# A change to a kernel

A Trainium2 kernel in Tile. Each change is traced through the code before it is run; then its result is given, and at the end why.

## The inputs

From the reference program:

~~~python
kernel_name = 'mk_cond_resid_d4_seqx_r2_0e01d8'
~~~

The reference program's inputs, by name, type and shape:

~~~text
x: float32 [128, 128, 512]
itok_B_0_7: int32 [128]
condB_deltat: float32 [128]
itok_B_0_63: int32 [128]
itok_B_0_8: int32 [128]
L0_cond_weight: float32 [8, 512, 512]
L0_cond_bias: float32 [8, 512]
L1_cond_amplitudes: float32 [64]
L1_cond_frequencies: float32 [64]
L2_cond_W: float32 [64, 512, 512]
L2_cond_b: float32 [64, 512]
L3_cond_W1: float32 [10, 512, 128]
L3_cond_b1: float32 [10, 128]
L3_cond_W2: float32 [10, 128, 512]
L3_cond_b2: float32 [10, 512]
L3_cond_gamma: float32 [10, 512]
L3_cond_beta: float32 [10, 512]
~~~

## The kernel

This version passes the check below.

~~~python
import math
from contextlib import ExitStack
import concourse.bass as bass
import concourse.tile as tile
from concourse import mybir
from concourse.bass import ds
from concourse.masks import make_identity
from concourse._compat import with_exitstack
F32 = mybir.dt.float32
F32R = mybir.dt.float32r
I32 = mybir.dt.int32
AF = mybir.ActivationFunctionType
ALU = mybir.AluOpType
ENG = mybir.EngineType
PSUM = bass.MemoryType.PSUM
P = 128
NB = 128
H = 512
C = 4
F = 64
LW = 2 * H + 1
NSUB = 8
NCAT = 64
NL = 10
LN_EPS = 1e-5
IN_RANGE = "the ids are clamped on the chip, and a slot is a rank among the samples"
@with_exitstack
def kernel_body(
    ctx: ExitStack,
    tc: tile.TileContext,
    xT: bass.AP,
    ids: bass.AP,
    times: bass.AP,
    w0: bass.AP,
    b0: bass.AP,
    w2: bass.AP,
    b2: bass.AP,
    lw_in: bass.AP,
    c2: bass.AP,
    gamma: bass.AP,
    beta: bass.AP,
    out: bass.AP,
):
    nc = tc.nc
    const = ctx.enter_context(tc.tile_pool(name="const", bufs=1))
    dram = ctx.enter_context(tc.tile_pool(name="dram", bufs=1, space=bass.MemoryType.DRAM))
    wraw = ctx.enter_context(tc.tile_pool(name="wraw", bufs=3))
    xin = ctx.enter_context(tc.tile_pool(name="xin", bufs=1))
    ident = const.tile([P, P], F32, name="ident")
    mhalf = const.tile([P, 1], F32, name="mhalf")
    m1T = const.tile([P, NB], F32, name="m1T")
    ccT = const.tile([P, NB, C], F32, name="ccT")
    slot = const.tile([5, NB], I32, name="slot")
    idk = const.tile([NB, 5], I32, name="idk")
    w0s = const.tile([P, NSUB * C * 2 * H], F32R, name="w0s")
    lw = const.tile([P, LW], F32, name="lw")
    gd = const.tile([P, 2, H], F32, name="gd")
    rows_d = dram.tile([NB, H], F32, name="rows_d")
    cs_d = dram.tile([NB, 3, F], F32, name="cs_d")
    gd_d = dram.tile([NL, 2, H], F32, name="gd_d")
    tops = (NB - 1, NSUB - 1, NCAT - 1, NL - 1, 1)
    def diag(w, k, eng=nc.gpsimd):
        blk = bass.AP(tensor=w.tensor, offset=w.offset + 2 * k * P, ap=[list(w.ap[0]), [H + P, 2], [1, P]])
        idn = bass.AP(tensor=ident.tensor, offset=ident.offset, ap=[list(ident.ap[0]), [0, 2], [1, P]])
        eng.tensor_tensor(blk, blk, idn, ALU.add)
    S = [dict() for _ in range(NB + 1)]
    def val_of(j, i, eng):
        return nc.values_load(
            slot[j : j + 1, i : i + 1],
            engines=[eng],
            min_val=0,
            max_val=tops[j],
            skip_runtime_bounds_check_because=IN_RANGE,
        )
    def load_x(i):
        S[i]["x"] = xin.tile([P, C, P], F32, name="x", bufs=2)
        b = val_of(0, i, ENG.SP)
        nc.sync.dma_start(out=S[i]["x"], in_=xT[ds(b, 1)].rearrange("o p c t -> p (o c) t"))
    def load_cs(i):
        S[i]["cs"] = xin.tile([P, 3, F], F32, name="cs", bufs=2)
        nc.sync.dma_start(out=S[i]["cs"], in_=cs_d[i : i + 1].to_broadcast([P, 3, F]))
    def load_w2(i, k):
        w = wraw.tile([P, 2, H], F32, name="w")
        if k == 0:
            S[i]["cat"] = val_of(2, i, ENG.SP)
        nc.sync.dma_start(out=w, in_=w2[ds(S[i]["cat"], 1), k].rearrange("o p c h -> p (o c) h"))
        S[i]["w", k] = w
    def load_row(i):
        S[i]["row"] = xin.tile([P, H], F32, name="row")
        nc.sync.dma_start(out=S[i]["row"], in_=rows_d[i : i + 1].to_broadcast([P, H]))
    def load_b0(i):
        S[i]["b0"] = xin.tile([P, H], F32, name="b0")
        b = val_of(1, i, ENG.SP)
        nc.sync.dma_start(out=S[i]["b0"], in_=b0[ds(b, 1)].to_broadcast([P, H]))
    def turn_sin(i):
        d = S[i]
        d["xs"] = xin.tile([P, C, P], F32, name="xs")
        sn = d["cs"][:, 1:3, :].rearrange("p t f -> p (t f)")
        nc.gpsimd.tensor_tensor(d["xs"], d["x"], bcast(sn, C), ALU.mult)
    def turn_cos(i):
        d = S[i]
        xv = d["x"].rearrange("p c (t f) -> p (c t) f", t=2)
        nc.gpsimd.tensor_tensor(xv, xv, bcast(d["cs"][:, 0, :], 2 * C), ALU.mult)
    def bcast(a, n):
        return bass.AP(tensor=a.tensor, offset=a.offset, ap=[list(a.ap[0]), [0, n], list(a.ap[-1])])
    def turn_sum(i):
        d = S[i]
        xs = d["xs"]
        swp = bass.AP(tensor=xs.tensor, offset=xs.offset + F, ap=[list(xs.ap[0]), [P, C], [-F, 2], [1, F]])
        xv = d["x"].rearrange("p c (t f) -> p c t f", t=2)
        nc.vector.tensor_tensor(xv, xv, swp, ALU.add)
    def xsplit_h(i):
        d = S[i]
        d["xth"] = xin.tile([P, C, P], F32R, name="xth")
        nc.scalar.copy(d["xth"], d["x"])
    def xsplit_l(i):
        d = S[i]
        d["xtl"] = xin.tile([P, C, P], F32R, name="xtl")
        nc.vector.tensor_tensor(d["xtl"], d["x"], d["xth"].bitcast(F32), ALU.subtract)
    lrow = [lw[0:NL, j * H : (j + 1) * H] for j in range(2)]
    NQ = 2 * NSUB
    RING = 7
    WARM, WARM_Q = 11, 11
    with tc.tile_pool(name="pro", bufs=1) as pro, tc.tile_pool(
        name="prop", bufs=1, space=PSUM
    ) as prop, tc.manual_schedule():
        raws = {}
        def ring():
            return pro.tile([P, 2, H], F32, name="w0raw", bufs=RING)
        def w0_load(q):
            raws[q] = ring()
            nc.sync.dma_start(out=raws[q], in_=w0[q // 2, q % 2])
        def w0_part(q):
            return w0s[:, ds(q * 4 * H, 4 * H)].rearrange("p (c t h) -> p c t h", c=2, t=2)
        def w0_high(q):
            diag(raws[q], q % 2, nc.gpsimd if 8 <= q < 13 else nc.vector)
            nc.scalar.copy(w0_part(q)[:, :, 0, :], raws[q])
        def w0_low(q):
            raw, dst = raws.pop(q), w0_part(q)
            eng = nc.gpsimd if q == 4 else nc.vector
            eng.tensor_tensor(dst[:, :, 1, :], raw, dst[:, :, 0, :].bitcast(F32), ALU.subtract)
        idt = pro.tile([NB, 3 + NB], I32, name="idt")
        nc.sync.dma_start(out=idt, in_=ids)
        daf = pro.tile([NB, 1 + 2 * F], F32, name="daf")
        nc.scalar.dma_start(out=daf, in_=times)
        dtc, amp, freq = daf[:, 0:1], daf[:, 1 : 1 + F], daf[:, 1 + F :]
        for q in range(RING):
            w0_load(q)
        iot = pro.tile([P, NB], F32, name="iot")
        nc.gpsimd.iota(iot, [[1, NB]], base=0, channel_multiplier=0, allow_small_or_imprecise_dtypes=True)
        val = pro.tile([NB, 5], F32, name="val")
        nc.gpsimd.iota(val[:, 0:1], [[0, 1]], base=0, channel_multiplier=1, allow_small_or_imprecise_dtypes=True)
        nc.gpsimd.memset(mhalf, -0.5)
        make_identity(nc, ident)
        dtb = pro.tile([NB, F], F32, name="dtb")
        nc.vector.tensor_scalar(dtb, iot[:, 0:F], 0.0, dtc, ALU.mult, ALU.add)
        pw = pro.tile([NB, F], F32, name="pw")
        nc.gpsimd.tensor_tensor(pw, amp, dtb, ALU.pow)
        krow = pro.tile([P, NB], F32, name="krow")
        nc.vector.tensor_scalar(krow, idt[:, 3:], 0, NL - 1, ALU.max, ALU.min)
        nc.vector.scalar_tensor_tensor(krow, krow, float(NB), iot, ALU.mult, ALU.add)
        for j in range(3):
            nc.vector.tensor_scalar(val[:, j + 1 : j + 2], idt[:, j : j + 1], 0, tops[j + 1], ALU.max, ALU.min)
        kcol = pro.tile([NB, 2], F32, name="kcol")
        nc.vector.tensor_scalar(kcol[:, 1:2], val[:, 3:4], float(NB), None, ALU.mult)
        nc.vector.tensor_tensor(kcol[:, 0:1], kcol[:, 1:2], val[:, 0:1], ALU.add)
        cnt = pro.tile([NB, 2], F32, name="cnt")
        for j in range(2):
            less = pro.tile([NB, NB], F32, name="less", bufs=2)
            nc.vector.tensor_scalar(less, krow, kcol[:, j : j + 1], None, ALU.is_lt)
            nc.vector.tensor_reduce(cnt[:, j : j + 1], less, mybir.AxisListType.X, ALU.add)
        hot = pro.tile([NB, NB], F32, name="hot")
        nc.vector.tensor_scalar(hot, iot, cnt[:, 0:1], None, ALU.is_equal)
        nc.vector.tensor_tensor(val[:, 4:5], cnt[:, 0:1], cnt[:, 1:2], ALU.is_equal)
        sp = prop.tile([5, NB], F32, name="sp")
        nc.tensor.matmul(sp, lhsT=val, rhs=hot, start=True, stop=True)
        cp = prop.tile([NB, 5], F32, name="cp")
        nc.tensor.matmul(cp, lhsT=hot, rhs=val, start=True, stop=True)
        ang = pro.tile([NB, F], F32, name="ang")
        kk = pro.tile([NB, F], F32, name="kk")
        red = pro.tile([NB, F], F32, name="red")
        nred = pro.tile([NB, 2, F], F32, name="nred")
        sn = pro.tile([NB, 2, F], F32, name="sn")
        t3 = pro.tile([NB, 3, F], F32, name="t3")
        m1 = pro.tile([NB, 2, F], F32, name="m1")
        csl = pro.tile([NB, 3 * F], F32, name="csl")
        def angles():
            nc.vector.tensor_scalar(ang, freq, dtc, None, ALU.mult)
            magic = 12582912.0
            nc.vector.tensor_scalar(kk, ang, 1.0 / (2.0 * math.pi), magic, ALU.mult, ALU.add)
            nc.vector.tensor_scalar(kk, kk, magic, None, ALU.subtract)
            nc.vector.scalar_tensor_tensor(red, kk, -6.28125, ang, ALU.mult, ALU.add)
            nc.vector.scalar_tensor_tensor(red, kk, -(2.0 * math.pi - 6.28125), red, ALU.mult, ALU.add)
            pim = 3.1415925
            nc.vector.tensor_scalar(red, red, pim, -pim, ALU.min, ALU.max)
            nc.vector.tensor_scalar(nred[:, 0, :], red, -1.0, None, ALU.mult)
            nc.vector.tensor_tensor(nred[:, 0, :], red, nred[:, 0, :], ALU.max)
            nc.vector.tensor_scalar(nred[:, 1, :], nred[:, 0, :], -1.0, math.pi / 2.0, ALU.mult, ALU.add)
        def tables():
            nc.vector.tensor_tensor(t3[:, 1, :], sn[:, 0, :], pw, ALU.mult)
            nc.vector.tensor_tensor(t3[:, 0, :], sn[:, 1, :], pw, ALU.mult)
            nc.vector.tensor_scalar(t3[:, 2, :], t3[:, 1, :], -1.0, None, ALU.mult)
            nc.vector.tensor_scalar(t3[:, 0, :], t3[:, 0, :], 1.0, None, ALU.add)
            nc.vector.tensor_tensor(m1[:, 0, :], t3[:, 0, :], t3[:, 1, :], ALU.subtract)
            nc.vector.tensor_tensor(m1[:, 1, :], t3[:, 0, :], t3[:, 1, :], ALU.add)
        def tables_by_slot():
            rt = prop.tile([P, 3 * F + NB], F32, name="rt")
            cst, mst = rt[:, 0 : 3 * F], rt[:, 3 * F :]
            nc.tensor.matmul(cst, lhsT=hot, rhs=t3.rearrange("p t f -> p (t f)"), start=True, stop=True)
            nc.tensor.matmul(mst, lhsT=m1.rearrange("p t f -> p (t f)"), rhs=hot, start=True, stop=True)
            nc.scalar.copy(csl, cst)
            nc.sync.dma_start(out=cs_d.rearrange("b t f -> b (t f)"), in_=csl)
            nc.scalar.copy(m1T, mst)
        w0_high(0)
        w0_high(1)
        nc.vector.tensor_copy(slot, sp)
        nc.vector.tensor_copy(idk, cp)
        for q in range(NQ):
            if q < 10:
                w0_high(q + 2)
            w0_low(q)
            if 10 <= q < NQ - 2:
                w0_high(q + 2)
            if q + RING < NQ:
                w0_load(q + RING)
            if q == 0:
                angles()
            if q == 2:
                nc.scalar.activation(sn[:, 0, :], red, AF.Sin)
                nc.scalar.activation(sn[:, 1, :], nred[:, 1, :], AF.Sin)
                for j, src in enumerate((beta, c2)):
                    nc.sync.dma_start(out=lrow[j], in_=src)
                nc.sync.dma_start(out=gd_d[:, 0, :], in_=gamma)
            if q == 3:
                tables()
            if q == 4:
                tables_by_slot()
                load_x(0)
                nc.gpsimd.tensor_tensor(lrow[0], lrow[0], lrow[1], ALU.subtract)
            if q == 6:
                load_cs(0)
                nc.sync.dma_start(out=gd_d[:, 1, :], in_=lrow[0])
                load_cs(1)
            if q == 8:
                load_w2(0, 0)
                load_b0(0)
                load_w2(0, 1)
                load_x(1)
            if q == 10:
                for j, (src, k) in enumerate(((b2, 2), (c2, 3))):
                    nc.gpsimd.indirect_dma_start(
                        gd[:, j, :], None, src, bass.IndirectOffsetOnAxis(ap=idk[:, k : k + 1], axis=0)
                    )
                turn_sin(0)
                turn_cos(0)
                nc.gpsimd.tensor_tensor(gd[:, 0, :], gd[:, 0, :], gd[:, 1, :], ALU.add)
                nc.sync.dma_start(out=rows_d, in_=gd[:, 0, :])
                load_row(0)
                turn_sin(1)
                turn_cos(1)
            if q == 11:
                turn_sum(0)
                xsplit_h(0)
            if q == 13:
                xsplit_l(0)
        warm = prop.tile([P, H], F32, name="warm")
        for n in range(WARM):
            nc.tensor.matmul(
                warm, lhsT=w0s[:, ds(WARM_Q * 4 * H, P)], rhs=w0s[:, ds(WARM_Q * 4 * H + H, H)], start=True, stop=True
            )
    act = ctx.enter_context(tc.tile_pool(name="act", bufs=1))
    psum = ctx.enter_context(tc.tile_pool(name="psum", bufs=1, space=PSUM))
    def c2_columns(i):
        tp = psum.tile([P, C, P], F32, name="pt")
        for c in range(C):
            nc.tensor.transpose(tp[:, c, :], gd[:, 1, c * P : (c + 1) * P], ident)
        nc.scalar.mul(ccT.rearrange("p b c -> p c b"), tp, -1.0)
    def load_lw(i):
        d = S[i]
        d["lang"] = val_of(3, i, ENG.SP)
        d["chg"] = val_of(4, i, ENG.SP)
        nc.sync.dma_start(
            out=lw,
            in_=lw_in[ds(d["lang"], 1)].rearrange("o p h -> p (o h)"),
            cond=d["chg"] > 0,
            cond_hint=None if i == 0 else False,
        )
    def load_gd(i):
        d = S[i]
        nc.sync.dma_start(
            out=gd,
            in_=gd_d[ds(d["lang"], 1)].to_broadcast([P, 2, H]),
            cond=d["chg"] > 0,
            cond_hint=None if i == 0 else False,
        )
    def wsplit_h(i, c):
        d = S[i]
        d["wh", c] = act.tile([P, H], F32R, name="wh", bufs=6)
        nc.scalar.copy(d["wh", c], d["w", c // 2][:, c % 2, :])
    def wsplit_l(i, c):
        d = S[i]
        d["wl", c] = act.tile([P, H], F32R, name="wl", bufs=4)
        eng = nc.gpsimd if c == 3 else nc.vector
        eng.tensor_tensor(d["wl", c], d["w", c // 2][:, c % 2, :], d["wh", c].bitcast(F32), ALU.subtract)
    def l0_reg(i):
        S[i]["sub"] = val_of(1, i, ENG.PE)
    def l0(i, lo, hi):
        d = S[i]
        if lo == 0:
            d["p0"] = psum.tile([P, H], F32, name="p0")
        for n in range(lo, hi):
            c, k = divmod(n, 3)
            xa = d["xtl" if k == 2 else "xth"]
            off = (2 * c + (1 if k == 1 else 0)) * H
            nc.tensor.matmul(
                d["p0"],
                lhsT=xa[:, c, :],
                rhs=w0s[:, ds(d["sub"] * (C * 2 * H) + off, H)],
                start=(n == 0),
                stop=(n == 11),
            )
    def x2(i):
        d = S[i]
        d["x2"] = act.tile([P, H], F32, name="x2")
        nc.vector.scalar_tensor_tensor(d["x2"], d["b0"], m1T[:, i : i + 1], d["p0"], ALU.mult, ALU.add)
    def t2(i):
        d = S[i]
        d["pr"] = psum.tile([P, C, P], F32, name="pr")
        for c in range(C):
            nc.tensor.transpose(d["pr"][:, c, :], d["x2"][:, c * P : (c + 1) * P], ident)
    def x2_row(i):
        x2 = S[i]["x2"]
        nc.gpsimd.tensor_tensor(x2, x2, S[i]["row"], ALU.add)
    def x2_h(i):
        d = S[i]
        d["xh"] = act.tile([P, C, P], F32R, name="xh")
        nc.scalar.copy(d["xh"], d["pr"])
    def x2_l(i):
        d = S[i]
        d["xl"] = act.tile([P, C, P], F32R, name="xl")
        nc.vector.tensor_tensor(d["xl"], d["pr"], d["xh"].bitcast(F32), ALU.subtract)
    L2_ORDER = []
    for pair in (0, 1):
        for c in (2 * pair, 2 * pair + 1):
            L2_ORDER += [("xh", "wh", c), ("xh", "wl", c)]
        for c in (2 * pair, 2 * pair + 1):
            L2_ORDER += [("xl", "wh", c)]
    def l2(i):
        d = S[i]
        d["p2"] = psum.tile([P, H], F32, name="p2")
        for n, (xa, wa, c) in enumerate(L2_ORDER):
            nc.tensor.matmul(d["p2"], lhsT=d[xa][:, c, :], rhs=d[wa, c], start=(n == 0), stop=(n == 11))
    def usum(i):
        d = S[i]
        d["u"] = act.tile([P, H], F32, name="u", bufs=3)
        nc.vector.tensor_tensor(d["u"], d["p2"], d["x2"], ALU.add)
    def vrow_of(i):
        u = S[i]["u"]
        nc.gpsimd.tensor_tensor(u, u, gd[:, 1, :], ALU.add)
    def t3(i):
        d = S[i]
        d["pt"] = psum.tile([P, C, P], F32, name="pt")
        for c in range(C):
            nc.tensor.transpose(d["pt"][:, c, :], d["u"][:, c * P : (c + 1) * P], ident)
    def u_t(i):
        d = S[i]
        d["uT"] = act.tile([P, C, P + 1], F32, name="uT")
        nc.scalar.copy(d["uT"][:, :, 0:P], d["pt"])
        nc.gpsimd.tensor_copy(d["uT"][:, :, P], ccT[:, i, :])
    def h1(i):
        d = S[i]
        d["ph"] = psum.tile([P, P + 1], F32, name="ph")
        for c in range(C):
            nc.tensor.matmul(
                d["ph"], lhsT=lw[:, c * P : (c + 1) * P], rhs=d["uT"][:, c, :], start=(c == 0), stop=(c == C - 1)
            )
    def hbias(i):
        d = S[i]
        d["hb"] = act.tile([P, 1], F32, name="hb")
        nc.vector.tensor_tensor(d["hb"], d["ph"][:, P : P + 1], lw[:, 2 * H : 2 * H + 1], ALU.add)
    def relu(i):
        d = S[i]
        d["h"] = act.tile([P, P], F32, name="h")
        nc.scalar.activation(d["h"], d["ph"][:, 0:P], AF.Relu, bias=d["hb"])
    def h2(i):
        d = S[i]
        d["py"] = psum.tile([P, H], F32, name="py", bufs=2)
        nc.tensor.matmul(d["py"], lhsT=d["h"], rhs=lw[:, H : 2 * H], start=True, stop=True)
    def ysum(i):
        d = S[i]
        d["y"] = act.tile([P, H], F32, name="y")
        sm = act.tile([P, 1], F32, name="sm")
        nc.vector.scalar_tensor_tensor(d["y"], d["py"], 0.0, d["u"], ALU.add, ALU.add, accum_out=sm)
        d["nm"] = act.tile([P, 1], F32, name="nm")
        nc.vector.tensor_scalar(d["nm"], sm, -1.0 / H, None, ALU.mult)
    def square(i):
        d = S[i]
        d["vs"] = act.tile([P, 1], F32, name="vs")
        nc.scalar.activation(d["py"], d["y"], AF.Square, bias=d["nm"], accum_out=d["vs"])
    def rstd(i):
        d = S[i]
        va = act.tile([P, 1], F32, name="va")
        nc.gpsimd.tensor_scalar(va, d["vs"], 1.0 / H, LN_EPS, ALU.mult, ALU.add)
        d["rs"] = act.tile([P, 1], F32, name="rs")
        nc.gpsimd.tensor_tensor(d["rs"], va, mhalf, ALU.pow)
    def scaled(i):
        d = S[i]
        d["o"] = act.tile([P, H], F32, name="o")
        nc.vector.scalar_tensor_tensor(d["o"], d["y"], d["nm"], gd[:, 0, :], ALU.add, ALU.mult)
    def final(i):
        d = S[i]
        nc.vector.scalar_tensor_tensor(d["o"], d["o"], d["rs"], d["u"], ALU.mult, ALU.add)
    def store(i):
        b = val_of(0, i, ENG.SP)
        nc.sync.dma_start(out=out[ds(b, 1)].rearrange("o p h -> (o p) h"), in_=S[i]["o"])
    OPS = {
        "cs": (load_cs, 2), "x": (load_x, 2), "w2.0": (load_w2, 1, 0), "w2.1": (load_w2, 1, 1),
        "b0": (load_b0, 1), "row": (load_row, 0), "lw": (load_lw, -2), "gd": (load_gd, -2), "store": (store, -3),
        "sin0": (turn_sin, 1), "cos0": (turn_cos, 1), "sin": (turn_sin, 2), "cos": (turn_cos, 2), "sum": (turn_sum, 1), "xth": (xsplit_h, 1), "xtl": (xsplit_l, 0),
        "reg": (l0_reg, 1), "l0.a": (l0, 0, 0, 2), "l0.b": (l0, 0, 2, 12), "x2": (x2, 0),
        "t2": (t2, -1), "xh": (x2_h, -1), "xl": (x2_l, -1), "x2row": (x2_row, -1),
        "wh0": (wsplit_h, 0, 0), "wh1": (wsplit_h, 0, 1), "wh2": (wsplit_h, 0, 2), "wh3": (wsplit_h, 0, 3),
        "wl0": (wsplit_l, 0, 0), "wl1": (wsplit_l, 0, 1), "wl2": (wsplit_l, 0, 2), "wl3": (wsplit_l, -1, 3),
        "l2": (l2, -1), "u": (usum, -1), "t3": (t3, -1),
        "uT": (u_t, -2), "h1": (h1, -2), "hb": (hbias, -2), "relu": (relu, -2),
        "h2": (h2, -3), "y": (ysum, -3), "sq": (square, -3), "o": (scaled, -3), "v": (vrow_of, -3),
        "rs": (rstd, -3), "fin": (final, -3), "ccT": (c2_columns, -1),
    }
    STEP = (
        "t2 cs uT xtl x xh l0.a h2 lw xl wl3 w2.0 x2row row wh0 wh1 l2 y sq o v rs gd wh2 wl0 sum sin cos u wh3 "
        "fin store wl1 w2.1 l0.b xth x2 b0 h1 hb relu wl2 reg t3"
    )
    ORDER = {
        0: "l0.a l0.b wh0 wh1 wl0 wl1 w2.0 wh2 wh3 x2 sum cs x wl2 w2.1 b0 xth reg",
        1: STEP.replace("t2 cs", "t2 ccT").replace("x2row", "x2row sin0 cos0 cs"),
        NB: "t2 uT xh h2 lw xl wl3 x2row l2 y sq o h1 hb relu v rs gd u t3 fin store",
        NB + 1: "uT h2 lw h1 y hb relu sq o v rs gd fin store",
        NB + 2: "h2 y sq o v rs fin store",
    }
    with tc.manual_schedule():
        l0_reg(0)
        for a in range(NB + 3):
            for name in ORDER.get(a, STEP).split():
                f, k, *args = OPS[name]
                if 0 <= a + k < NB:
                    f(a + k, *args)
            if a >= 3:
                S[a - 3].clear()
def kernel(**inputs):
    import numpy as _np
    import concourse.bacc as _bacc
    import concourse.tile as _tile
    from concourse import mybir as _mybir
    from concourse.bass_utils import run_bass_kernel_spmd as _run
    def parts(a):
        n, k, m = a.shape
        return a.reshape(n, k // P, P, m).transpose(0, 2, 1, 3)
    def halves(a):
        n, k, m = a.shape
        return a.reshape(n, 2, 2, P, m).transpose(0, 1, 3, 2, 4)
    g = {k: _np.asarray(v) for k, v in inputs.items()}
    ids = [g[k] for k in ("itok_B_0_7", "itok_B_0_63", "itok_B_0_8")]
    by_sample = [g["L1_cond_amplitudes"], g["L1_cond_frequencies"]]
    even_first = g["x"].reshape(NB, F, 2, H).transpose(0, 3, 2, 1).reshape(NB, H, P)
    data = {
        "xT": parts(even_first),
        "ids": _np.concatenate([_np.stack(ids, axis=1), _np.broadcast_to(ids[2], (NB, NB))], axis=1),
        "times": _np.concatenate(
            [g["condB_deltat"][:, None]] + [_np.broadcast_to(a, (NB, F)) for a in by_sample], axis=1
        ),
        "w0": halves(g["L0_cond_weight"].transpose(0, 2, 1)),
        "b0": g["L0_cond_bias"],
        "w2": halves(g["L2_cond_W"]),
        "b2": g["L2_cond_b"],
        "lw_in": _np.concatenate(
            [parts(g["L3_cond_W1"]).reshape(NL, P, H), g["L3_cond_W2"], g["L3_cond_b1"][:, :, None]], axis=2
        ),
        "c2": g["L3_cond_b2"],
        "gamma": g["L3_cond_gamma"],
        "beta": g["L3_cond_beta"],
    }
    nc = _bacc.Bacc("TRN2", target_bir_lowering=False, num_devices=1)
    arrays, args = {}, []
    for name, a in data.items():
        a = _np.ascontiguousarray(a)
        arrays[f"in_{name}_dram"] = a
        args.append(
            nc.dram_tensor(f"in_{name}_dram", a.shape, _mybir.dt.from_np(a.dtype), kind="ExternalInput").ap()
        )
    args.append(nc.dram_tensor("out_0_dram", (NB, P, H), F32, kind="ExternalOutput").ap())
    with _tile.TileContext(nc) as tc:
        kernel_body(tc, *args)
    r = _run(nc, [arrays], core_ids=[0])
    return r.results[0]["out_0_dram"].reshape(NB, 2, F, H).transpose(0, 2, 1, 3).reshape(NB, P, H)
~~~

## The check

Each version is built for the chip and then run in the instruction-level simulator with its race detector on. The run must end, and the outputs must be finite and agree with the reference within bounds. A version can fail by a data race, a semaphore race, a deadlock, NaN or inf, wrong values, a read of memory that it has not written, or a refusal by the build. The simulator fills memory that was never written with NaN and refuses most reads of bytes that still belong to an earlier tile. Tile gives a tile its slot at its first write; tiles of one tag take their slots in the order in which the code first writes them, while other ready work may be reordered; a deadlock over slots is found when the kernel is built. The race detector takes semaphore waits and drains, with what follows from them, as order. Queue order serves between TensorE's matmuls and transposes, except in the row-tile case below; on another engine it does not order a compute instruction's write after an earlier compute instruction's read, whatever the distance. It also counts as data races, when nothing orders them, two engines on one PSUM bank and 32-partition quadrant, reads included; two matmuls from different row tiles of one tiling mode into one bank and quadrant; and two Pool instructions in which different Q7 cores both read or both write the same 16 partitions, the cores being counted from each operand's start partition. A wait on an engine's compute instruction covers its earlier compute instructions. Most reads of SBUF or PSUM bytes last written under another tensor's name are refused, padding included.

## Change 1, to the kernel above

~~~diff
--- before.py
+++ after.py
@@ -120,7 +120,7 @@
     lrow = [lw[0:NL, j * H : (j + 1) * H] for j in range(2)]
     NQ = 2 * NSUB
     RING = 7
-    WARM, WARM_Q = 11, 11
+    WARM, WARM_Q = 10, 12
     with tc.tile_pool(name="pro", bufs=1) as pro, tc.tile_pool(
         name="prop", bufs=1, space=PSUM
     ) as prop, tc.manual_schedule():
@@ -211,16 +211,21 @@
             nc.scalar.copy(csl, cst)
             nc.sync.dma_start(out=cs_d.rearrange("b t f -> b (t f)"), in_=csl)
             nc.scalar.copy(m1T, mst)
+        def gather(j, src, k):
+            nc.gpsimd.indirect_dma_start(
+                gd[:, j, :], None, src, bass.IndirectOffsetOnAxis(ap=idk[:, k : k + 1], axis=0)
+            )
         w0_high(0)
         w0_high(1)
         nc.vector.tensor_copy(slot, sp)
         nc.vector.tensor_copy(idk, cp)
         for q in range(NQ):
-            if q < 10:
+            if q < 11:
                 w0_high(q + 2)
             w0_low(q)
-            if 10 <= q < NQ - 2:
-                w0_high(q + 2)
+            if q == 13:
+                w0_high(14)
+                w0_high(15)
             if q + RING < NQ:
                 w0_load(q + RING)
             if q == 0:
@@ -246,11 +251,10 @@
                 load_b0(0)
                 load_w2(0, 1)
                 load_x(1)
+            if q == 9:
+                gather(0, b2, 2)
             if q == 10:
-                for j, (src, k) in enumerate(((b2, 2), (c2, 3))):
-                    nc.gpsimd.indirect_dma_start(
-                        gd[:, j, :], None, src, bass.IndirectOffsetOnAxis(ap=idk[:, k : k + 1], axis=0)
-                    )
+                gather(1, c2, 3)
                 turn_sin(0)
                 turn_cos(0)
                 nc.gpsimd.tensor_tensor(gd[:, 0, :], gd[:, 0, :], gd[:, 1, :], ALU.add)
@@ -258,11 +262,10 @@
                 load_row(0)
                 turn_sin(1)
                 turn_cos(1)
-            if q == 11:
+            if q == 13:
                 turn_sum(0)
                 xsplit_h(0)
-            if q == 13:
-                xsplit_l(0)
+        xsplit_l(0)
         warm = prop.tile([P, H], F32, name="warm")
         for n in range(WARM):
             nc.tensor.matmul(
~~~

### Trace

1. The diff, hunk by hunk.
- Hunk 1 sets `WARM, WARM_Q = 10, 12`: one warm matmul fewer, with operands from part 12 of `w0s` instead of part 11; output is the PSUM tile `warm`.
- Hunk 2a adds the helper `gather(j, src, k)`, holding the old indirect DMA into `gd[:, j, :]` indexed by `idk[:, k : k + 1]`.
- Hunk 2b changes the calls to `w0_high`: guard `q < 10` becomes `q < 11`; the block `10 <= q < NQ - 2` becomes `if q == 13: w0_high(14); w0_high(15)`. These touch the `w0raw` ring (7 slots) and `w0s`.
- Hunk 3 moves the b2 gather to trip 9 and leaves the c2 gather in trip 10. Buffers: `gd`, `idk`.
- Hunk 4 moves `turn_sum(0)` and `xsplit_h(0)` from trip 11 to trip 13, and `xsplit_l(0)` from trip 13 to after the loop. Buffers: `x`, `xs`, `xth`, `xtl`.

2. Hunk 1. `lhsT=w0s[:, ds(WARM_Q * 4 * H, P)]` starts at 12*2048 = 24576 and takes 128 columns; `rhs` starts at 24576 + 512 = 25088 and takes 512 columns. Within part 12 the layout is `(c t h)` with c=2, t=2, h=512, so columns 24576..25087 are c=0 high and 25088..25599 are c=0 low. Question: are both written before the warm matmuls? High 12 depends on which trip calls `w0_high(12)`, checked in step 4; low 12 comes from `w0_low(12)` in trip 12. Both are traced before the warm loop, and Tile puts the dependency on `w0s`. The output is 128 x 512 fp32, one 2 KiB bank, with `start=True`. Nothing fails here.

3. Hunk 2a and hunk 3. `gather(0, b2, 2)` in trip 9 reads `idk`, written by `nc.vector.tensor_copy(idk, cp)` ahead of the loop. It writes `gd[:, 0, :]`. The next user is `nc.gpsimd.tensor_tensor(gd[:, 0, :], gd[:, 0, :], gd[:, 1, :], ALU.add)` in trip 10, after `gather(1, c2, 3)`. Question: could the add read before the data lands? The Trainium skill's DMA page says landing is known only by the completion semaphore's full count, and Tile emits that wait because the add reads a tile the DMAs write. The offsets and destination are the old ones, both issued from GpSimd. Between the two gathers sits trip 10's `w0_high(12)`, whose `diag` on GpSimd touches only the raw tile and `ident`. Closed.

4. Hunk 2b, the loop by hand, with NQ = 16. Before the loop: `w0_high(0)`, `w0_high(1)`.
- Trip 0: `0 < 11`, so `w0_high(2)`, then `w0_low(0)`, then `w0_load(7)`.
- Trip 6: `w0_high(8)`, `w0_low(6)`, `w0_load(13)`.
- Trip 8: `w0_high(10)`, `w0_low(8)`, `w0_load(15)`.
- Trip 9: `w0_high(11)`, `w0_low(9)`.
- Trip 10: `10 < 11`, so `w0_high(12)`, then `w0_low(10)`.
- Trip 11: `11 < 11` is false; only `w0_low(11)`.
- Trip 12: only `w0_low(12)`.
- Trip 13: `w0_low(13)`, then `w0_high(14)`, `w0_high(15)`.
- Trip 14: `w0_low(14)`. Trip 15: `w0_low(15)`.
The highs called are 0, 1, 2..12, 14, 15: fifteen parts out of sixteen. The old code called 2..11 by the first guard and 12, 13, 14, 15 by the second.

5. Question: does anything else produce high 13? `w0_high` is the only function with `nc.scalar.copy(w0_part(q)[:, :, 0, :], raws[q])`, and its call sites are those listed. No other line writes `w0s` except `eng.tensor_tensor(dst[:, :, 1, :], ...)` in `w0_low`, which fills the t=1 halves. So part 13, columns 26624..28671, never receives its t=0 halves: 26624..27135 (c=0) and 27648..28159 (c=1). The `diag` of `raws[13]` is missing as well.

6. Who reads those columns first? `w0_low(13)` in trip 13 executes `tensor_tensor(dst[:, :, 1, :], raw, dst[:, :, 0, :].bitcast(F32), ALU.subtract)` on VectorE. `raw` is `raws.pop(13)`, loaded in trip 6, so Python raises no KeyError and the builder has a written operand there. The second operand is `w0s` bytes no instruction has written. `w0s` lies in `const`, a pool open for the whole kernel and allocated once, so an earlier tile's bytes are not an explanation; the memory is simply unwritten, which the simulator fills with NaN. No data from another instruction can arrive late and cover it.

7. Does the read always happen? Yes: `w0_low(13)` depends on no runtime value. The low half of part 13 would become NaN, and any sample with sub id 6 would then multiply it in `l0` through `rhs=w0s[:, ds(d["sub"] * (C * 2 * H) + off, H)]`. That is later than the read itself.

8. Ring slots, for a hang. Tile 14 is loaded in trip 7 into the slot freed by tile 7's `w0_low(7)`, and tile 15 in trip 8 after `w0_low(8)`; both lows precede their loads in trace order. `w0_high(14)` and `w0_high(15)` in trip 13 precede lows 14 and 15. No later load waits on 9..15. No cycle appears.

9. Hunk 4. `turn_sum(0)` in trip 13 follows `turn_sin(0)` and `turn_cos(0)` of trip 10; `xsplit_h(0)` follows the sum; `xsplit_l(0)` after the loop reads `x` and `xth`, both written. `l0(0)` comes afterwards in the main schedule and uses `xth` and `xtl`. Tags `xth` and `xtl` each have their first tile here, so no slot is held up. This place holds.

10. Weighing. The gathers, the ring, the warm operands and the moved turns close by dependencies and by written ranges. The one fault is the skipped `w0_high(13)`: on every schedule `w0_low(13)` reads the t=0 halves of part 13 of `w0s`, which nothing writes. NaN downstream is the consequence, but the unwritten read is met first. The forecast is a failure as a read of never-written memory, with NaN as the nearest alternative description.

Verdict before the run: it reads memory that it has not written, or goes out of bounds (chance of passing: 2 in 100).

### Result

The version read memory that it had not written, or went out of bounds.

~~~text
RuntimeError: Attempt to read data for sbuf tensor w0s_72 (id: 12) accessed memory that's uninitialized
~~~

## Trying a fix

Step 5 found it: `w0s_72` in the message is `w0s`, and `w0_low(13)` reads high halves that no call of `w0_high` wrote. The changed guard `q < 11` stops at part 12, and trip 13 resumes at 14. A repair must supply `w0_high(13)` before `w0_low(13)`.

~~~diff
--- before.py
+++ after.py
@@ -221,5 +221,5 @@
         nc.vector.tensor_copy(idk, cp)
         for q in range(NQ):
-            if q < 11:
+            if q < 12:
                 w0_high(q + 2)
             w0_low(q)
~~~

Trip 11 now calls `w0_high(13)` on the raw tile loaded in trip 6, so all sixteen parts get high halves before their lows. No tile is added. The remaining risk is the single `xs` slot: `turn_sin(1)` holds Pool until `turn_sum(0)`, which now follows three more VectorE trips. Part 13's `diag` runs on VectorE, and part 12's on Pool is traced before `turn_sin(1)`, so no cycle forms. A pass is likely. Chance of passing: 93 in 100.

The patched version passed the check.

The pass confirms that part 13 now gets its high halves before its low ones. The patch cures the fault, adds no order beyond what that call needs, and gives up no part of the change. Against the kernel before the change, `turn_sum(0)` follows two more trips, 12 and 13; the forecast's three is right only as a count of all the trips after `turn_sin(1)`, trip 11 included. The moved gathers, turns and warm operands passed together, none tested alone, and the patched version was not run on a chip.

## Why change 1 failed

The deciding rule, that a version can fail by a read of memory that it has not written, is stated in the check. Before the change the two guards met: `q < 10` ended at part 11, and `10 <= q < NQ - 2` began at part 12 and ran to 15.

A chip would be harmed too (not run): `l0` uses those columns as weights for every sample with sub id 6, and they would hold leftover bytes. The low halves would be taken from those bytes too, and the identity that `diag` adds would be missing from part 13.

The trace in hindsight. The forecast was right, by the real cause. Steps 4 to 6 decided it: listing the calls, finding no other writer of the high halves, and following `w0_low(13)` to its read.

Step 9 falls short at "so no slot is held up", without effect on the finding: it looks only at `xth` and `xtl`. The tag `xs` has one slot, so `turn_sin(1)` of trip 10 must wait until `turn_sum(0)`, now in trip 13, has read the first `xs` tile. That is no cycle, because nothing that VectorE does before that sum needs GpSimd work traced after `turn_sin(1)`.

The failing run shows that the build accepts the version and that the unwritten read is met before any NaN output. It did not test the moved code past the failure; the patched version keeps those moves and passed.

To carry over. When a change shifts the guards that split one sequence of calls between several conditions, list every index called and confirm that each part is produced before it is read, and only once where, as with `diag`, a second call would change it.
